# A change to a kernel

A Trainium2 kernel in raw Bass for eight cores. Each change is traced through the code before it is run; then its result is given, and at the end why.

## The inputs

From the reference program:

~~~python
kernel_name = 'mk_adaln_d1_jaxref_2048_d534ad'
def setup_inputs(seed: int = 0):
    np.random.seed(seed)
    _w = jnp.asarray
    def _L0_attn_setup():
        import jax, jax.numpy as jnp
        import numpy as np
        B, S, DIM = (2, 2048, 2048)
        NUM_HEADS, HEAD_DIM, KV_PER = (16, 128, 1)
        NUM_KV = NUM_HEADS * KV_PER
        QKV_OUT = (NUM_HEADS + 2 * NUM_KV) * HEAD_DIM
        key = jax.random.key(seed)
        k1, k2, k3 = jax.random.split(key, 3)
        x = jax.random.normal(k1, (B, S, DIM), dtype=jnp.float32)
        w_qkv = jax.random.normal(k2, (DIM, QKV_OUT), dtype=jnp.float32) * DIM ** (-0.5)
        w_out = jax.random.normal(k3, (NUM_HEADS * HEAD_DIM, DIM), dtype=jnp.float32) * (NUM_HEADS * HEAD_DIM) ** (-0.5)
        return {'x': x, 'w_qkv': w_qkv, 'w_out': w_out}
    _L0_attn_in = _L0_attn_setup()
    def _L0_ffn_setup():
        import jax, jax.numpy as jnp
        import numpy as np
        BLOCK_SIZE = 128
        TOP_K = 16
        key = jax.random.key(seed)
        ks = jax.random.split(key, 6)
        B, S, D = (4, 2048, 2048)
        I, R, NB = (8192, 128, 64)
        s = lambda k, shape, fan_in: jax.random.normal(k, shape, jnp.float32) * (1.0 / np.sqrt(fan_in))
        return {'x': jax.random.normal(ks[0], (B, S, D), jnp.float32), 'gate_w': s(ks[1], (I, D), D), 'up_w': s(ks[2], (I, D), D), 'down_w': s(ks[3], (D, I), I), 'router_w1': s(ks[4], (R, D), D), 'router_w2': s(ks[5], (NB, R), R)}
    _L0_ffn_in = _L0_ffn_setup()
    _L0_c = _w((lambda *s: np.random.randn(*s).astype(np.float32) * 0.05)(8, 2048))
    _L0_wmod = _w((lambda *s: np.random.randn(*s).astype(np.float32) * 0.05)(2048, 6 * 2048) * (2048 ** -0.5))
    _d = {
        "L0_attn_x": _L0_attn_in["x"],
        "L0_attn_w_qkv": _L0_attn_in["w_qkv"],
        "L0_attn_w_out": _L0_attn_in["w_out"],
        "L0_ffn_gate_w": _L0_ffn_in["gate_w"],
        "L0_ffn_up_w": _L0_ffn_in["up_w"],
        "L0_ffn_down_w": _L0_ffn_in["down_w"],
        "L0_ffn_router_w1": _L0_ffn_in["router_w1"],
        "L0_ffn_router_w2": _L0_ffn_in["router_w2"],
        "L0_c": _L0_c,
        "L0_wmod": _L0_wmod,
    }
    _x0 = _d["L0_attn_x"]
    _d["L0_attn_x"] = jax.random.normal(jax.random.fold_in(jax.random.key(seed), 1), (8, 2048, 2048), dtype=_x0.dtype)
    del _x0
    return _d
~~~

## The kernel

This version passes the check below. Parts that the changes do not touch are left out, as marked.

~~~python
import numpy as np
import concourse.bass as bass
import concourse.mybir as mybir
from concourse.bass_utils import run_bass_kernel_spmd
F32 = mybir.dt.float32
BF16 = mybir.dt.bfloat16
AF = mybir.ActivationFunctionType
OP = mybir.AluOpType
AX = mybir.AxisListType.X
S, D, NT, NDC, H, I, NB = 2048, 2048, 16, 16, 16, 8192, 64
EXP_BIAS = -12.0
QK_SCALE = 1.0 / 128.0 ** 0.5
NSLOT = H * 32
GRP = 8
NGRP = NB // GRP
class Chain:
    def __init__(self, e, sem):
        self.e, self.sem, self.n = e, sem, 0
    def step(self, ins):
        ins.then_inc(self.sem, 1)
        self.n += 1
    def last(self):
        if self.n:
            self.e.wait_ge(self.sem, self.n)
LATE = {450: ("q", 15, 0, 4), 454: ("k", 15, 0, 4), 458: ("k", 15, 1, 4), 462: ("k", 15, 2, 4),
        466: ("k", 15, 3, 8), 474: ("q", 15, 1, 8), 482: ("q", 15, 2, 8), 490: ("q", 15, 3, 8)}
class Fills:
# ... lines 28 to 46 left out
    def take(self):
        self.n += 1
        return self.n - 1
    @staticmethod
    def has_tr(s):
        return s % 8 == 2 and s >= 10
    @staticmethod
    def tr_of(s):
        return (s - 10) // 8
    @staticmethod
    def at(s):
        h, r = divmod(s, 32)
        j = r // 2
        if h >= 14:
            return LATE[s][:3] if s in LATE else None
        if j % 2 == 1:
            return "v", h // 2 + 1, (h % 2) * 8 + j // 2
        j //= 2
        return ("q" if j < 4 else "k"), h + 1, j % 4
    @staticmethod
    def work(s):
        if s < 448:
            return Fills.at(s - s % 2) + (8 * (s % 2), 8 * (s % 2) + 8)
        for s0 in LATE:
            kind, a, b, n = LATE[s0]
            if s0 <= s < s0 + n:
                return kind, a, b, (s - s0) * 16 // n, (s - s0 + 1) * 16 // n
        return None
    @staticmethod
    def piece(s):
        k = {0: 0, 2: 1, 3: 2, 4: 3, 6: 4}.get(s % 8)
        return None if k is None or 5 * (s // 8) + k >= 256 else 5 * (s // 8) + k
    def w_last(self, w):
        return (self.q if w % 2 == 0 else self.k)[w // 2, 3]
FILL = Fills()
def ffn_round(r):
    if r < 9:
        return divmod(r, 3)
    if r < 12:
        return r - 9, 3
    G, q = divmod(r, 32)
    if q < 20:
        return divmod(r, 4)
    strip, b = divmod(q - 20, 3)
    return GRP * G + 5 + b, strip
def down_before(r):
    G, q = divmod(r, 32)
    if q >= 26:
        return ((G, q - 26),)
    if G and q in (1, 2):
        return ((G - 1, q + 5),)
    return ()
def first_dcs(step):
    return range((step - 6) * 8 // 5, (step - 5) * 8 // 5) if step >= 6 else ()
BLOCK_END = {}
for _r in range(4 * NB):
    BLOCK_END[ffn_round(_r)[0]] = _r
def build_nc():
    nc = bass.Bass("TRN2", target_bir_lowering=False)
    x_hbm = nc.dram_tensor("x", [S, D], F32, kind="ExternalInput").ap()
    c_h = nc.dram_tensor("c", [1, D], F32, kind="ExternalInput").ap()
    wmp_h = nc.dram_tensor("wmod_first", [2 * D, D], F32, kind="ExternalInput").ap()
    wmod_h = nc.dram_tensor("wmod", [4 * D, D], F32, kind="ExternalInput").ap()
    wqk_h = nc.dram_tensor("wqk", [H * 2 * 128, D], F32, kind="ExternalInput").ap()
    wv_h = nc.dram_tensor("wv", [8 * 128, 2 * D], F32, kind="ExternalInput").ap()
    wout_h = nc.dram_tensor("w_out", [4 * 128, 8192], F32, kind="ExternalInput").ap()
    wgu_h = nc.dram_tensor("wgu", [I, 2 * D], F32, kind="ExternalInput").ap()
    wd_h = nc.dram_tensor("wd", [I, D], F32, kind="ExternalInput").ap()
    r1_h = nc.dram_tensor("r1T", [128, D], F32, kind="ExternalInput").ap()
    r2_h = nc.dram_tensor("r2T", [128, NB], F32, kind="ExternalInput").ap()
    y_hbm = nc.dram_tensor("y", [S, D], F32, kind="ExternalOutput").ap()
    acc_h = nc.dram_tensor("acc", [S, D], F32, kind="Internal").ap()
    vec_h = nc.dram_tensor("vec", [2, D], F32, kind="Internal").ap()
    maskT_h = nc.dram_tensor("maskT", [NB, S], BF16, kind="Internal").ap()
    def alloc(name, shape, dt):
        return nc.alloc_sbuf_tensor(name, shape, dt).ap()
    g_rows = alloc("g_rows", [32, 128], F32)
    ident = alloc("ident", [128, 128], BF16)
    identf = alloc("identf", [128, 128], F32)
    r2T = alloc("r2T_sb", [128, NB], F32)
    modv = alloc("modv", [128, 96], F32)
# ... lines 128 to 139 left out
    m8 = alloc("m8", [128, 8], F32)
    R1 = alloc("R1", [128, 32768], BF16)
    R2 = alloc("R2", [128, 32768], BF16)
    M = alloc("M", [128, 37952], BF16)
    PS = nc.alloc_psum_tensor("PS", [128, 4096], F32).ap()
    def bank(i):
        return PS[:, 512 * i:512 * (i + 1)]
    def bankb(i):
        return bank(i).bitcast(BF16)
    def mb(byte, n):
        return M[:, byte // 2:byte // 2 + n]
    def mf(byte, n):
        return M[:, byte // 2:byte // 2 + 2 * n].bitcast(F32)
    hT = R1.rearrange("p (s c t) -> p s c t", s=4, c=16)
    combT = R2.rearrange("p (c t) -> p c t", c=16)
    h2T = combT
    x_a = [R2[:, 4096 * j:4096 * (j + 1)].bitcast(F32) for j in range(8)]
    x_a += [R1[:, 24576 + 4096 * j:28672 + 4096 * j].bitcast(F32) for j in range(2)]
    x_a += [mf(59520, 2048), mf(67712, 2048)]
    pt = [mb(2048 * j, 1024) for j in range(2)]
# ... lines 160 to 163 left out
    wqk = [mb(39040 + 4096 * j, 2048).rearrange("p (c j) -> p c j", c=16) for j in range(3)]
    wv = [mb(51328 + 8192 * j, 4096).rearrange("p (c j) -> p c j", c=16) for j in range(2)]
    wm = [mb(67712 + 1024 * j, 512) for j in range(4)]
    silu_rep = mb(71808, 2048)
    wm_p = [mb(4096 + 4096 * j, 2048).rearrange("p (c j) -> p c j", c=16) for j in range(8)]
    c_rep = x_a[4]
    c_rows = parts[0:32, 0:128]
    xs = [mf(b, 2048) for b in (51328, 59520, 4096, 20480, 12288)]
    ga_rep = mf(39040, 2048)
    lo = [mb(47232 + 1024 * j, 512) for j in range(4)]
    f32b = [mf(2048 * j, 512) for j in range(2)]
    r1f = xs[1]
    r1hi = mb(67712, 2048).rearrange("p (c j) -> p c j", c=16)
    r1lo = mb(71808, 2048).rearrange("p (c j) -> p c j", c=16)
    rr = mf(32832, 512)
    lg = mf(34880, 256)
    lz = mf(35904, 64)
    lz2 = mf(36160, 64)
    mask_tm = mb(36416, 256)
    mask_fm = mb(36928, 512)[0:64, :]
    wo = [R1[:, 8192 * j:8192 * (j + 1)].rearrange("p (c j) -> p c j", c=16) for j in range(4)]
    gu = [R1[:, 4096 * j:4096 * (j + 1)].rearrange("p (a c j) -> p a c j", a=2, c=16) for j in range(3)]
    hid = R1[:, 16384:32768].rearrange("p (b t) -> p b t", b=GRP)
    mrep = [mb(39040 + 1024 * j, 512) for j in range(8)]
    sil = [mb(28736 + 1024 * j, 512) for j in range(2)]
    um = [mb(30784 + 1024 * j, 512) for j in range(2)]
    wd = [mb(b + 4096 * j, 2048) for b in (4096, 51328) for j in range(4)]
    ys = [mf(20480, 2048), R1[:, 12288:16384].bitcast(F32), mf(67712, 2048)]
    gb_rep = [mf(0, 1024), mf(47232, 1024)]
    def sem(name):
        return nc.alloc_semaphore(name)
    s_gi, s_mk4 = sem("gp_init"), sem("mask_part")
    s_con, s_one, s_c, s_cc, s_r2 = sem("con"), sem("ones"), sem("c_in"), sem("c_col_in"), sem("r2_in")
    s_dv = sem("dve_step")
    s_silu, s_ct = sem("silu_c"), sem("c_tr")
    s_wmp = [sem(f"wmp_in{j}") for j in range(8)]
    s_wm = [sem(f"wm_in{j}") for j in range(4)]
    s_mod, s_ca1, s_stt = sem("mod"), sem("ca1"), sem("mod_piece")
    s_xa = [sem(f"x_in{j}") for j in range(12)]
    s_var, s_rt, s_ln, s_xh = sem("ln_var"), sem("ln_root"), sem("ln_stat"), sem("xhat")
    s_t, s_ta, s_td = sem("x_tr"), sem("x_ev_act"), sem("x_ev_dve")
    s_wqk = [sem(f"wqk_in{j}") for j in range(3)]
    s_wv = [sem(f"wv_in{j}") for j in range(2)]
    s_u, s_ue = sem("fill_mm"), sem("fill_ev")
    s_s, s_exp, s_pv, s_cst = sem("s_mm"), sem("exp"), sem("pv_mm"), sem("norm")
    s_gc, s_vec, s_ga, s_gb = sem("gate_cols"), sem("vec_out"), sem("ga_in"), sem("gb_in")
    s_cb1 = sem("cb1")
    s_wo = [sem(f"wo_in{j}") for j in range(4)]
    s_r1, s_r1s = sem("r1_in"), sem("r1_split")
    s_op, s_x1 = sem("op_mm"), sem("x1")
    s_xs = [sem(f"xs_in{j}") for j in range(5)]
    s_xo = [sem(f"x1_out{j}") for j in range(5)]
    s_var2, s_rt2, s_ln2, s_xh2 = sem("ln2_var"), sem("ln2_root"), sem("ln2_stat"), sem("xhat2")
    s_t2, s_f, s_hi, s_lo = sem("h2_tr"), sem("h2_f32"), sem("h2_hi"), sem("h2_lo")
    s_z, s_rr, s_lg, s_mk = sem("rz_mm"), sem("rr"), sem("lg_mm"), sem("mask")
    s_mt, s_mf, s_mo = sem("mask_tr"), sem("mask_fm"), sem("mask_out")
    s_mr = [sem(f"mrep_in{j}") for j in range(8)]
    s_gu = [sem(f"gu_in{j}") for j in range(3)]
    s_wd = [sem(f"wd_in{j}") for j in range(8)]
    s_g, s_up, s_si, s_um, s_hid = sem("g_mm"), sem("u_mm"), sem("silu"), sem("um"), sem("hid")
    s_dn, s_y, s_yl = sem("dn_mm"), sem("y_add"), sem("y_last")
    s_yi = [sem(f"y_in{j}") for j in range(3)]
    s_yo = [sem(f"y_out{j}") for j in range(3)]
    def pe_fill(e, u, kind, a, b, first, last):
        dst = bank(6 + u % 2)
        if first == 0:
            if u >= 2:
                e.wait_ge(s_ue, u - 1)
            if kind == "v":
                e.wait_ge(s_wv[a % 2], 16 * (a // 2 + 1))
            else:
                w = 2 * a + (kind == "k")
                e.wait_ge(s_wqk[w % 3], 16 * (w // 3 + 1))
        for dc in range(first, last):
            if kind == "v":
                mm = e.matmul(dst[:, 0:256], hT[:, b // 4, dc, (b % 4) * 128:(b % 4) * 128 + 128], wv[a % 2][:, dc, :],
                              start=(dc == 0), stop=(dc == 15))
            else:
                w = 2 * a + (kind == "k")
                mm = e.matmul(dst, wqk[w % 3][:, dc, :], hT[:, b, dc, :],
                              start=(dc == 0), stop=(dc == 15))
        if last == 16:
            mm.then_inc(s_u, 1)
    def pe_gate_tr(e):
        u = FILL.gate
        e.wait_ge(s_ue, u - 1)
        e.wait_ge(s_gc, 2)
        e.matmul(bank(6 + u % 2)[0:32, 0:128], gcol, identf, start=True, stop=True, is_transpose=True
                 ).then_inc(s_u, 1)
    def pe_head_tr(e, qi):
        u = FILL.tr[qi]
        e.wait_ge(s_ue, u - 1)
        e.wait_ge(s_cst, qi + 1)
        for st in range(4):
            mm = e.matmul(bankb(6 + u % 2)[:, st * 128:(st + 1) * 128],
                          cst[qi % 2][:, st * 128:(st + 1) * 128], ident,
                          start=(st == 0), stop=(st == 3), is_transpose=True)
        mm.then_inc(s_u, 1)
    def pe_x_tr(e, t, strip, dc):
        bk = t % 4 if t >= 48 else t % 2
        if t in (50, 51):
            e.wait_ge(s_ue, 4)
        elif t >= 2:
            back = t - 4 if t >= 52 else t - 2
            e.wait_ge(s_ta if t % 2 == 0 else s_td, back // 2 + 1)
        for k in range(4):
            i = 4 * strip + k
            if dc == 0:
                e.wait_ge(s_xh, i + 1)
            mm = e.matmul(bank(bk)[:, k * 128:(k + 1) * 128], x_a[i % 12][:, dc * 128:(dc + 1) * 128],
                          identf, start=(k == 0), stop=(k == 3), is_transpose=True)
        mm.then_inc(s_t, 1)
    def pe_mod(e, dc):
        if dc >= 2:
            e.wait_ge(s_ca1, dc - 1)
        for half in range(2):
            m = 2 * dc + half
            e.wait_ge(s_wmp[m % 8], 16 * (m // 8 + 1))
            for kc in range(16):
                mm = e.matmul(bank(6 + dc % 2)[:, half:half + 1], wm_p[m % 8][:, kc, :], silu_col[:, kc:kc + 1],
                              start=(half == 0 and kc == 0), stop=(kc == 15), skip_group_check=True)
        mm.then_inc(s_mod, 1)
    def pe_first_fills(e, dc):
        if dc == 0:
            e.wait_ge(s_wv[0], 16)
            e.wait_ge(s_wqk[0], 16)
            e.wait_ge(s_wqk[1], 16)
        e.wait_ge(s_ta if dc % 2 == 0 else s_td, 3 * dc // 2 + 1)
        for k in range(4):
            mm = e.matmul(bank(2 + k // 2)[:, (k % 2) * 256:(k % 2) * 256 + 256],
                          hT[:, 0, dc, k * 128:(k + 1) * 128], wv[0][:, dc, :],
                          start=(dc == 0 and k % 2 == 0), stop=(dc == 15), skip_group_check=True)
            if dc == 15:
                mm.then_inc(s_u, 1)
        for k in range(2):
            mm = e.matmul(bank(4 + k), wqk[k][:, dc, :], hT[:, 0, dc, :], start=(dc == 0), stop=(dc == 15))
            if dc == 15:
                mm.then_inc(s_u, 1)
    def pe_scores(e, s):
        h, r = divmod(s, 32)
        q, g = divmod(r, 8)
        if s >= 2:
            e.wait_ge(s_exp, s - 1)
        if g == 0:
            e.wait_ge(s_ue, FILL.q[h, q] + 1)
        if q == 0 and g % 2 == 0:
            e.wait_ge(s_ue, FILL.k[h, g // 2] + 1)
        for k in range(2):
            t = 2 * g + k
            mm = e.matmul(bank(2 * (s % 2) + k), kT[h % 2][:, t * 128:(t + 1) * 128],
                          qT[h % 2][:, q * 512:(q + 1) * 512], start=True, stop=True)
        mm.then_inc(s_s, 1)
    def pe_values(e, s):
        h, r = divmod(s, 32)
        q, g = divmod(r, 8)
# ... lines 319 to 363 left out
    def pe_logits(e, s):
        e.wait_ge(s_rr, s + 1)
        if s == 0:
            e.wait_ge(s_r2, 16)
            e.wait_ge(s_ue, FILL.n)
        else:
            e.wait_ge(s_mk, s)
        for tt in range(4):
            mm = e.matmul(bank(7)[:, tt * 64:(tt + 1) * 64], rr[:, tt * 128:(tt + 1) * 128], r2T,
                          start=True, stop=True, skip_group_check=True)
        mm.then_inc(s_lg, 1)
    def pe_mask_tr(e, s):
        e.wait_ge(s_mk, s + 1)
        for tt in range(4):
            mm = e.matmul(bankb(6)[0:64, tt * 128:(tt + 1) * 128], mask_tm[:, tt * 64:(tt + 1) * 64], ident,
                          start=(tt == 0), stop=(tt == 3), is_transpose=True)
        mm.then_inc(s_mt, 1)
    def pe_down(e, G, half):
        if G == 0 and half == 0:
            e.wait_ge(s_mf, 4)
        e.wait_ge(s_hid, 32 * G + 23 + 3 * (half // 2))
        for i in range(2 * half, 2 * half + 2):
            for n in range(4):
                k = G * 64 + 4 * i + n
                if k >= 4:
                    e.wait_ge(s_y, k - 3)
                for b in range(GRP):
                    if i == 0 and n == 0:
                        e.wait_ge(s_wd[b], 16 * (G + 1))
                    mm = e.matmul(bank(4 + k % 4), hid[:, b, i * 128:(i + 1) * 128],
                                  wd[b][:, n * 512:(n + 1) * 512], start=(b == 0), stop=(b == GRP - 1))
                mm.then_inc(s_dn, 1)
    def pe(e):
        e.wait_ge(s_con, 4)
        e.wait_ge(s_cc, 32)
        e.matmul(bank(0)[:, 0:32], c_rows, identf[0:32, 0:32], start=True, stop=True, is_transpose=True
                 ).then_inc(s_ct, 1)
        e.wait_ge(s_silu, 1)
        for step in range(NDC):
            pe_mod(e, step)
            for dc in first_dcs(step):
                for strip in range(3):
                    pe_x_tr(e, 3 * dc + strip, strip, dc)
                if dc:
                    pe_first_fills(e, dc - 1)
        pe_first_fills(e, 15)
        e.wait_ge(s_ca1, 16)
        u = 6
        for strip in range(1, 4):
            if strip == 3:
                for dc in range(NDC):
                    pe_x_tr(e, 48 + dc, 3, dc)
            e.wait_ge(s_ta, 32 if strip == 3 else 24)
            e.wait_ge(s_td, 32 if strip == 3 else 24)
            for k in range(4):
                pe_fill(e, u + k, "v", 0, 4 * strip + k, 0, 16)
            pe_fill(e, u + 4, "q", 0, strip, 0, 16)
            pe_fill(e, u + 5, "k", 0, strip, 0, 16)
            u += 6
        e.wait_ge(s_ue, 24)
        e.wait_ge(s_one, 2)
        pe_scores(e, 0)
        for s in range(NSLOT):
            if s + 1 < NSLOT:
                pe_scores(e, s + 1)
            if FILL.has_tr(s):
                pe_head_tr(e, FILL.tr_of(s))
            if s == 448:
                pe_gate_tr(e)
            f = FILL.work(s)
            if f:
                kind, a, b, first, last = f
# ... lines 436 to 438 left out
        for i in range(NT):
            for n in range(4):
# ... lines 441 to 454 left out
                if i >= 4:
# ... lines 456 to 461 left out
                    if i % 4 == 1 and n == 3:
                        pe_mask_tr(e, s)
        for G in range(NGRP):
            for r in range(32 * G, 32 * G + 32):
                for d in down_before(r):
# ... lines 467 to 470 left out
                else:
                    e.wait_ge(s_si, r - 1)
                e.wait_ge(s_gu[b % 3], 16 * (b // 3 + 1))
                e.wait_ge(s_hi, 16 * (strip + 1))
                for dc in range(16):
# ... lines 476 to 483 left out
                for dc in range(16):
                    mm = e.matmul(bank(2 * (r % 2) + 1), gu[b % 3][:, 1, dc, :],
                                  h2T[:, dc, strip * 512:(strip + 1) * 512],
                                  start=(dc == 0), stop=(dc == 15))
                mm.then_inc(s_up, 1)
                if 1 <= r <= 4:
                    for dc in range(4 * r - 4, 4 * r):
# ... lines 491 to 493 left out
                if r == 6:
                    pe_mask_tr(e, 3)
        pe_down(e, NGRP - 1, 6)
        pe_down(e, NGRP - 1, 7)
    def act_root(e, i, var, root):
        o = 8 * (i % 2)
        e.wait_ge(var, i + 1)
        e.activation(lnt[:, o + 1:o + 2], lnt[:, o:o + 1], AF.Sqrt).then_inc(root, 1)
    def act_xhat(e, i):
        if i in (0, 12):
            act_root(e, i, s_var, s_rt)
        if i not in (11, 15):
            act_root(e, i + 1, s_var, s_rt)
        e.wait_ge(s_ln, i + 1)
        e.activation(x_a[i % 12], x_a[i % 12], AF.Identity, scale=rstd[:, i:i + 1], bias=nmr[:, i:i + 1]
                     ).then_inc(s_xh, 1)
    def act_x_ev(e, t, strip, dc):
        e.wait_ge(s_t, t + 1)
        e.wait_ge(s_ca1, dc + 1)
        e.activation(hT[:, strip, dc, :], bank(t % 4 if t >= 48 else t % 2), AF.Identity,
                     scale=ca1[:, dc:dc + 1], bias=modv[:, dc:dc + 1]).then_inc(s_ta, 1)
    def act_fill_ev(e, strip, j):
        u = 6 * strip + j
        e.wait_ge(s_u, u + 1 if strip else (2, 2, 4, 4, 5, 6)[j])
        if strip:
            src = bank(6 + u % 2)
        else:
            src = bank((2, 2, 3, 3, 4, 5)[j])[:, 256 * (j % 2) if j < 4 else 0:]
        if j < 4:
            e.activation(vv[0][:, 4 * strip + j, :, 0:128], src[:, 0:256].rearrange("p (a c) -> p a c", a=2),
                         AF.Copy).then_inc(s_ue, 1)
        else:
            dst = (qT if j == 4 else kT)[0]
            e.activation(dst[:, strip * 512:(strip + 1) * 512], src, AF.Copy).then_inc(s_ue, 1)
    def act_xhat2(e, i):
        e.wait_ge(s_ln2, i + 1)
        e.wait_ge(s_xo[i % 5], 16 * (i // 5 + 1))
        e.activation(xs[i % 5], xs[i % 5], AF.Identity, scale=rstd[:, i:i + 1], bias=nmr[:, i:i + 1]
                     ).then_inc(s_xh2, 1)
    def act_hi(e, s, dc):
        t = 16 * s + dc
        e.wait_ge(s_t2, t + 1)
        if t >= 2:
            e.wait_ge(s_lo, t - 1)
        else:
            e.wait_ge(s_cb1, 1)
        e.activation(f32b[t % 2], bank(4 + t % 2), AF.Identity, scale=cb1[:, dc:dc + 1],
                     bias=modv[:, 48 + dc:49 + dc]).then_inc(s_f, 1)
        e.activation(h2T[:, dc, s * 512:(s + 1) * 512], bank(4 + t % 2), AF.Identity,
                     scale=cb1[:, dc:dc + 1], bias=modv[:, 48 + dc:49 + dc]).then_inc(s_hi, 1)
    def act_rr(e, s):
        e.wait_ge(s_z, 16 * (s + 1))
        if s:
            e.wait_ge(s_lg, s)
        e.activation(rr, bank(6), AF.Silu).then_inc(s_rr, 1)
    def act(e):
        e.wait_ge(s_ct, 1)
        e.activation(silu_col, bank(0)[:, 0:16], AF.Silu).then_inc(s_silu, 1)
        for i in range(12):
            act_xhat(e, i)
        for t in range(0, 48, 2):
            act_x_ev(e, t, t % 3, t // 3)
        for j in range(6):
            act_fill_ev(e, 0, j)
        for j in range(4):
            act_fill_ev(e, 1, j)
        act_xhat(e, 12)
        act_fill_ev(e, 1, 4)
        act_xhat(e, 13)
        act_fill_ev(e, 1, 5)
        act_fill_ev(e, 2, 0)
        act_fill_ev(e, 2, 1)
        act_xhat(e, 14)
        act_fill_ev(e, 2, 2)
        act_fill_ev(e, 2, 3)
        act_xhat(e, 15)
        act_fill_ev(e, 2, 4)
        act_fill_ev(e, 2, 5)
        for dc in range(0, 16, 2):
            act_x_ev(e, 48 + dc, 3, dc)
        for j in range(6):
            act_fill_ev(e, 3, j)
        e.wait_ge(s_c, 16)
        e.activation(silu_rep, c_rep, AF.Silu).then_inc(s_silu, 1)
        for s in range(NSLOT):
            e.wait_ge(s_s, s + 1)
            if s >= 2:
                e.wait_ge(s_pv, s - 1)
            else:
                e.wait_ge(s_con, 5)
            e.activation(pt[s % 2], PS[:, 1024 * (s % 2):1024 * (s % 2) + 1024], AF.Exp,
                         bias=gtmp[:, 31:32], scale=QK_SCALE).then_inc(s_exp, 1)
        for i in range(NT):
            if i >= 4 and i % 4 == 0:
                for dc in range(16):
                    act_hi(e, i // 4 - 1, dc)
            act_root(e, i, s_var2, s_rt2)
            if i >= 4 and i % 4 == 0:
                act_rr(e, i // 4 - 1)
            act_xhat2(e, i)
        for r in range(4 * NB):
            if 2 <= r <= 5:
                for dc in range(4 * r - 8, 4 * r - 4):
                    act_hi(e, 3, dc)
            if r == 5:
                act_rr(e, 3)
            e.wait_ge(s_g, r + 1)
            if r >= 2:
                e.wait_ge(s_hid, r - 1)
            e.activation(sil[r % 2], bank(2 * (r % 2)), AF.Silu).then_inc(s_si, 1)
    def dve_var(e, c, i, done):
        c.last()
        c.step(e.bn_aggr(mv[:, 2 * i:2 * i + 2], bnst))
        c.last()
        o = 8 * (i % 2)
        e.tensor_scalar(lnt[:, o:o + 1], mv[:, 2 * i + 1:2 * i + 2], 1e-5, None, OP.add).then_inc(done, 1)
    def dve_rstd(e, c, i, var, root, done):
        ve, sd, r0, a, b = (lnt[:, 8 * (i % 2) + j:8 * (i % 2) + j + 1] for j in range(5))
        e.wait_ge(root, i + 1)
        c.step(e.reciprocal(r0, sd))
        c.last()
        e.wait_ge(var, i + 1)
        c.step(e.scalar_tensor_tensor(a, r0, r0, ve, OP.mult, OP.mult))
        c.last()
        c.step(e.tensor_scalar(b, a, -0.5, 1.5, OP.mult, OP.add))
        c.last()
        c.step(e.tensor_mul(rstd[:, i:i + 1], r0, b))
        c.last()
        e.scalar_tensor_tensor(nmr[:, i:i + 1], mv[:, 2 * i:2 * i + 1], -1.0, rstd[:, i:i + 1],
                               OP.mult, OP.mult).then_inc(done, 1)
    def dve_stat(e, c, i):
        xt = x_a[i % 12]
        e.wait_ge(s_xa[i % 12], 16 * (i // 12 + 1))
        if i:
            e.wait_ge(s_var, i)
        if i >= 2:
            e.wait_ge(s_ln, i - 1)
        for q in range(4):
            c.step(e.bn_stats(bnst[:, 6 * q:6 * q + 6], xt[:, 512 * q:512 * (q + 1)]))
        dve_var(e, c, i, s_var)
    def dve_x_ev(e, t, strip, dc):
        e.wait_ge(s_t, t + 1)
        e.wait_ge(s_ca1, dc + 1)
        e.tensor_scalar(hT[:, strip, dc, :], bank(t % 4 if t >= 48 else t % 2), ca1[:, dc:dc + 1],
                        modv[:, dc:dc + 1], OP.mult, OP.add).then_inc(s_td, 1)
    def dve_fill_ev(e, u, kind, a, b):
        e.wait_ge(s_u, u + 1)
        src = bank(6 + u % 2)
        if kind == "v":
            e.tensor_copy(vv[a % 2][:, b, :, 0:128], src[:, 0:256].rearrange("p (a c) -> p a c", a=2)
                          ).then_inc(s_ue, 1)
        else:
            dst = (qT if kind == "q" else kT)[a % 2]
            e.tensor_copy(dst[:, b * 512:(b + 1) * 512], src).then_inc(s_ue, 1)
    def dve_head_ev(e, qi):
        u = FILL.tr[qi]
        h, q = divmod(qi, 4)
        e.wait_ge(s_u, u + 1)
        e.tensor_copy(combT[:, h, q * 512:(q + 1) * 512], bankb(6 + u % 2)[:, 0:512]).then_inc(s_ue, 1)
    def dve_norm(e, c, qi):
        acc = PS[:, 2048:3072].rearrange("p (b r) -> p b r", b=2)[:, :, 0:258] \
            .rearrange("p b (a j) -> p b a j", a=2)
        iv = inv4[:, 4 * (qi % 2):4 * (qi % 2) + 4].rearrange("p (b a j) -> p b a j", b=2, a=2)
        e.wait_ge(s_pv, 8 * qi + 8)
        if qi >= 2:
            e.wait_ge(s_u, FILL.tr[qi - 2] + 1)
        c.step(e.reciprocal(iv, acc[:, :, :, 128:129]))
        c.last()
        e.tensor_tensor(cst[qi % 2].rearrange("p (b a j) -> p b a j", b=2, a=2), acc[:, :, :, 0:128],
                        iv.to_broadcast([128, 2, 2, 128]), OP.mult).then_inc(s_cst, 1)
    def dve_gates(e, c, g):
        src = modv[:, 32 + 48 * g:48 + 48 * g]
        ta, tb = gtmp[:, 0:16], gcol[:, 16 * g:16 * g + 16]
        c.last()
        c.step(e.tensor_scalar(ta, src, 0.0, 2.0, OP.is_ge, OP.mult))
        c.step(e.scalar_tensor_tensor(tb, src, -1.0, src, OP.mult, OP.max))
        c.last()
        c.step(e.tensor_scalar(ta, ta, -1.0, None, OP.add))
        c.last()
        e.scalar_tensor_tensor(tb, tb, 0.25, ta, OP.max, OP.mult).then_inc(s_gc, 1)
# ... lines 674 to 688 left out
    def dve_ln2(e, c, i):
        dve_var(e, c, i, s_var2)
        dve_rstd(e, c, i, s_var2, s_rt2, s_ln2)
    def dve_lo(e, s, dc):
        t = 16 * s + dc
        e.wait_ge(s_f, t + 1)
        e.wait_ge(s_hi, t + 1)
        if t >= 4:
            e.wait_ge(s_z, t - 3)
        e.tensor_sub(lo[t % 4], f32b[t % 2], h2T[:, dc, s * 512:(s + 1) * 512]).then_inc(s_lo, 1)
# ... lines 699 to 716 left out
            c.step(e.match_replace(out=lz2, in_to_replace=m8, in_values=lz, imm_value=-1e30))
            c.last()
            e.tensor_tensor(mask_tm[:, tt * 64:(tt + 1) * 64], lgt, lz2, OP.not_equal
                            ).then_inc(s_mk4 if tt < 3 else s_mk, 1)
    def dve_mask_fm(e, s):
        e.wait_ge(s_mt, s + 1)
        if s:
            e.wait_ge(s_mo, 16 * s)
        e.tensor_copy(mask_fm, bankb(6)[0:64, 0:512]).then_inc(s_mf, 1)
    def dve_round(e, r):
        e.wait_ge(s_up, r + 1)
        e.wait_ge(s_mr[r % 8], 16 * (r // 8 + 1))
        b, strip = ffn_round(r)
        if r >= 2:
            e.wait_ge(s_hid, r - 1)
        e.tensor_mul(um[r % 2], bank(2 * (r % 2) + 1), mrep[r % 8]).then_inc(s_um, 1)
        e.wait_ge(s_um, r + 1)
        e.wait_ge(s_si, r + 1)
        if r // 32 and r % 32 < 4:
            e.wait_ge(s_dn, 64 * (r // 32) - 48 + 16 * strip)
        e.tensor_mul(hid[:, b % GRP, strip * 512:(strip + 1) * 512], um[r % 2], sil[r % 2]
                     ).then_inc(s_hid, 1)
    def dve_down(e, c, G, half):
        if G == 0 and half == 0:
            e.wait_ge(s_gb, 32)
        for i in range(2 * half, 2 * half + 2):
            k0 = G * 16 + i
            yt = ys[k0 % 3]
            e.wait_ge(s_yi[k0 % 3], 16 * (k0 // 3 + 1))
            for n in range(4):
                k = 4 * k0 + n
                bk = bank(4 + k % 4)
                e.wait_ge(s_dn, k + 1)
                c.step(e.tensor_mul(bk, bk, gb_rep[n // 2][:, (n % 2) * 512:(n % 2) * 512 + 512]))
                c.last()
                yn = yt[:, n * 512:(n + 1) * 512]
                e.tensor_add(yn, bk, yn).then_inc(s_y, 1)
    def dve(e):
        c = Chain(e, s_dv)
        e.memset(gtmp[:, 31:32], EXP_BIAS).then_inc(s_con, 1)
        for step in range(NDC):
            for i in (2 * step, 2 * step + 1) if step < 6 else ():
                dve_stat(e, c, i)
                if i:
                    dve_rstd(e, c, i - 1, s_var, s_rt, s_ln)
            if step == 5:
                dve_rstd(e, c, 11, s_var, s_rt, s_ln)
            src = bank(6 + step % 2)
            e.wait_ge(s_mod, step + 1)
            c.step(e.tensor_copy(modv[:, step:step + 1], src[:, 0:1]))
            e.tensor_scalar(ca1[:, step:step + 1], src[:, 1:2], 1.0, None, OP.add).then_inc(s_ca1, 1)
            c.last()
            for dc in first_dcs(step):
                for t in range(3 * dc, 3 * dc + 3):
                    if t % 2 == 1:
                        dve_x_ev(e, t, t % 3, dc)
        e.memset(vv[0][:, :, :, 128:129], 1.0).then_inc(s_one, 1)
        e.memset(vv[1][:, :, :, 128:129], 1.0).then_inc(s_one, 1)
        e.wait_ge(s_one, 2)
        for i in range(12, 16):
            dve_stat(e, c, i)
            if i > 12:
                dve_rstd(e, c, i - 1, s_var, s_rt, s_ln)
        dve_rstd(e, c, 15, s_var, s_rt, s_ln)
        for dc in range(1, 16, 2):
            dve_x_ev(e, 48 + dc, 3, dc)
        e.wait_ge(s_silu, 2)
        for s in range(NSLOT):
            if s % 2 == 1:
                f = FILL.work(s)
                if f and f[4] == 16:
                    kind, a, b = f[:3]
                    tile = {"v": FILL.v, "q": FILL.q, "k": FILL.k}[kind][a, b]
                    dve_fill_ev(e, tile, kind, a, b)
            if s == 449:
                e.wait_ge(s_u, FILL.gate + 1)
                e.tensor_copy(g_rows, bank(6 + FILL.gate % 2)[0:32, 0:128]).then_inc(s_ue, 1)
            m = FILL.piece(s)
            if m is not None:
                q = m % 4
                e.wait_ge(s_wm[q], 16 * (m // 4 + 1))
                e.scalar_tensor_tensor(wm[q], wm[q], 1.0, silu_rep[:, q * 512:(q + 1) * 512],
                                       OP.mult, OP.mult, accum_out=parts[:, m:m + 1]).then_inc(s_stt, 1)
# ... lines 800 to 823 left out
        for i in range(NT):
# ... lines 825 to 833 left out
            if i >= 5 and i % 4 == 1:
                dve_mask_fm(e, i // 4 - 1)
        for G in range(NGRP):
            for r in range(32 * G, 32 * G + 32):
                for d in down_before(r):
# ... lines 839 to 844 left out
                if 1 <= r <= 4:
                    for dc in range(4 * r - 4, 4 * r):
                        dve_lo(e, 3, dc)
        dve_down(e, c, NGRP - 1, 6)
        dve_down(e, c, NGRP - 1, 7)
    def sp_x2(e, i):
        if i >= 5:
            e.wait_ge(s_t2, 16 * ((i - 5) // 4 + 1))
        e.dma_start(xs[i % 5], x_hbm[i * 128:(i + 1) * 128, :]).then_inc(s_xs[i % 5], 16)
    def sp_mask(e, r):
        b, strip = ffn_round(r)
        if r >= 8:
            e.wait_ge(s_hid, r - 7)
        e.dma_start(mrep[r % 8], maskT_h[b:b + 1, strip * 512:(strip + 1) * 512].broadcast_to([128, 512])
                    ).then_inc(s_mr[r % 8], 16)
    def sp_y_load(e, k):
        i = k % 16
        if k >= 3:
            e.wait_ge(s_yo[k % 3], 16 * (k // 3))
        if k >= 16:
            e.wait_ge(s_yo[(k - 16) % 3], 16 * ((k - 16) // 3 + 1))
        e.dma_start(ys[k % 3], acc_h[i * 128:(i + 1) * 128, :]).then_inc(s_yi[k % 3], 16)
    def sp_mask_out(e, s):
        e.wait_ge(s_mf, s + 1)
        e.dma_start(maskT_h[:, s * 512:(s + 1) * 512], mask_fm).then_inc(s_mo, 16)
    def sp(e):
        for j in range(2):
            e.dma_start(c_rows[16 * j:16 * j + 16, :], c_h.rearrange("a (k p) -> (a k) p", p=128)
                        ).then_inc(s_cc, 16)
        e.dma_start(r2T, r2_h).then_inc(s_r2, 16)
        for i in range(16):
            if i == 12:
                e.wait_ge(s_t, 46)
            e.dma_start(x_a[i % 12], x_hbm[i * 128:(i + 1) * 128, :]).then_inc(s_xa[i % 12], 16)
        e.wait_ge(s_t, 48)
        e.dma_start(c_rep, c_h.broadcast_to([128, D])).then_inc(s_c, 16)
        e.wait_ge(s_u, FILL.v[7, 15] + 1)
        e.dma_start(r1f, r1_h).then_inc(s_r1, 16)
        sp_x2(e, 0)
        e.wait_ge(s_ue, FILL.gate + 1)
        e.dma_start(vec_h.rearrange("a (k p) -> (a k) p", p=128), g_rows).then_inc(s_vec, 16)
        e.wait_ge(s_pv, 448)
        sp_x2(e, 3)
        e.wait_ge(s_r1s, 8)
        sp_x2(e, 1)
        e.wait_ge(s_s, 480)
        sp_x2(e, 2)
        e.wait_ge(s_u, FILL.q[15, 3] + 1)
        e.wait_ge(s_vec, 16)
        e.dma_start(ga_rep, vec_h[0:1, :].broadcast_to([128, D])).then_inc(s_ga, 16)
        e.wait_ge(s_s, 512)
        sp_x2(e, 4)
        for i in range(NT):
            e.wait_ge(s_x1, 4 * (i + 1))
            e.dma_start(acc_h[i * 128:(i + 1) * 128, :], xs[i % 5]).then_inc(s_xo[i % 5], 16)
            if i >= 4 and i % 4 == 0:
                for j in range(i + 1, min(i + 5, NT)):
                    sp_x2(e, j)
            if i >= 5 and i % 4 == 1:
                sp_mask_out(e, i // 4 - 1)
        e.wait_ge(s_mo, 48)
        for r in range(9):
            sp_mask(e, r)
        e.wait_ge(s_vec, 16)
        e.wait_ge(s_z, 64)
        e.wait_ge(s_lo, 64)
        e.wait_ge(s_hi, 64)
        for hf in range(2):
            e.dma_start(gb_rep[hf], vec_h[1:2, hf * 1024:(hf + 1) * 1024].broadcast_to([128, 1024])
                        ).then_inc(s_gb, 16)
        sp_mask_out(e, 3)
        e.wait_ge(s_mo, 64)
        for j in range(5):
            e.wait_ge(s_xo[j], 16 * ((NT - 1 - j) // 5 + 1))
        e.wait_ge(s_t2, 64)
        e.wait_ge(s_op, 64)
        nmask = 9
        for G in range(NGRP):
            for i in range(NT):
                k = G * 16 + i
                ahead = min(32 * G + 34 + i // 2, 4 * NB)
                while nmask < ahead:
                    sp_mask(e, nmask)
                    nmask += 1
                    if nmask == 12:
                        sp_y_load(e, 0)
                        sp_y_load(e, 1)
                if k == 16 * NGRP - 1:
                    break
                e.wait_ge(s_y, 4 * (k + 1))
                dst = acc_h if G < NGRP - 1 else y_hbm
                e.dma_start(dst[i * 128:(i + 1) * 128, :], ys[k % 3]).then_inc(s_yo[k % 3], 16)
                if k + 2 < 16 * NGRP:
                    sp_y_load(e, k + 2)
        k = 16 * NGRP - 1
        for n in range(4):
            e.wait_ge(s_y, 4 * k + n + 1)
            e.dma_start(y_hbm[15 * 128:, n * 512:(n + 1) * 512], ys[k % 3][:, n * 512:(n + 1) * 512]
                        ).then_inc(s_yl, 16)
        for j in range(3):
            e.wait_ge(s_yo[j], 16 * len([k for k in range(16 * NGRP - 1) if k % 3 == j]))
        e.wait_ge(s_yl, 64)
    def gp_wqk(e, w):
        if w >= 3:
            e.wait_ge(s_u, FILL.w_last(w - 3) + 1)
        e.dma_start(wqk[w % 3].rearrange("p c j -> p (c j)"), wqk_h[w * 128:(w + 1) * 128, :]
                    ).then_inc(s_wqk[w % 3], 16)
    def gp_wv(e, p):
        if p >= 2:
            e.wait_ge(s_u, FILL.v[p - 2, 15] + 1)
        e.dma_start(wv[p % 2].rearrange("p c j -> p (c j)"), wv_h[p * 128:(p + 1) * 128, :]
                    ).then_inc(s_wv[p % 2], 16)
    def gp_wm(e, m):
        if m >= 4:
            e.wait_ge(s_stt, m - 3)
        j, q = divmod(m, 4)
        e.dma_start(wm[m % 4], wmod_h[j * 128:(j + 1) * 128, q * 512:(q + 1) * 512]).then_inc(s_wm[m % 4], 16)
    def gp_gu(e, b):
        if b >= 3:
            e.wait_ge(s_up, BLOCK_END[b - 3] + 1)
        e.dma_start(gu[b % 3].rearrange("p a c j -> p (a c j)"), wgu_h[b * 128:(b + 1) * 128, :]
                    ).then_inc(s_gu[b % 3], 16)
    def gp(e):
        e.memset(ident, 0.0).then_inc(s_gi, 1)
        e.memset(identf, 0.0).then_inc(s_gi, 1)
        e.wait_ge(s_gi, 2)
        e.affine_select(out=ident, in_=ident, compare_op=OP.not_equal, fill=1.0, base=0,
                        pattern=[[-1, 128]], channel_multiplier=1).then_inc(s_con, 2)
        e.affine_select(out=identf, in_=identf, compare_op=OP.not_equal, fill=1.0, base=0,
                        pattern=[[-1, 128]], channel_multiplier=1).then_inc(s_con, 2)
        for m in range(32):
            if m >= 8:
                e.wait_ge(s_mod, (m - 8) // 2 + 1)
            dc, half = divmod(m, 2)
            n = 16 * half + dc
            e.dma_start(wm_p[m % 8].rearrange("p c j -> p (c j)"), wmp_h[n * 128:(n + 1) * 128, :]
                        ).then_inc(s_wmp[m % 8], 16)
            if m == 11:
                gp_wv(e, 0)
                gp_wqk(e, 0)
                gp_wqk(e, 1)
        e.wait_ge(s_xa[1], 32)
        gp_wqk(e, 2)
        e.wait_ge(s_xa[3], 32)
        e.wait_ge(s_t, 48)
        for m in range(4):
            gp_wm(e, m)
        gp_wv(e, 1)
        for s in range(NSLOT):
            if s % 16 == 0 and s // 16 + 3 < 31:
                gp_wqk(e, s // 16 + 3)
            if s == 436:
                gp_wqk(e, 31)
            if s % 64 == 0 and s // 64 + 2 < 8:
                gp_wv(e, s // 64 + 2)
            m = FILL.piece(s)
            if m is not None and m + 4 < 256:
                gp_wm(e, m + 4)
        for n in range(4):
            e.wait_ge(s_u, (FILL.k[15, 0] if n == 0 else FILL.q[15, n]) + 1)
            e.dma_start(wo[n].rearrange("p c j -> p (c j)"), wout_h[n * 128:(n + 1) * 128, :]
                        ).then_inc(s_wo[n], 16)
        e.wait_ge(s_op, 61)
        gp_gu(e, 0)
        e.wait_ge(s_op, 62)
        gp_gu(e, 1)
        gp_gu(e, 2)
        for b in range(NB):
            G, j = divmod(b, GRP)
            if j == 0:
                if G:
                    e.wait_ge(s_dn, 64 * G)
                else:
                    e.wait_ge(s_t2, 64)
            if j < 4:
                for jj in (2 * j, 2 * j + 1):
                    e.dma_start(wd[jj], wd_h[(GRP * G + jj) * 128:(GRP * G + jj + 1) * 128, :]
                                ).then_inc(s_wd[jj], 16)
            if b + 3 < NB:
                gp_gu(e, b + 3)
    with nc.Block() as block:
        @block.tensor
        def _(e):
            pe(e)
        @block.scalar
        def _(e):
            act(e)
        @block.vector
        def _(e):
            dve(e)
        @block.sync
        def _(e):
            sp(e)
        @block.gpsimd
        def _(e):
            gp(e)
    return nc
_CACHE = {}
def _get_nc():
    if "nc" not in _CACHE:
        _CACHE["nc"] = build_nc()
    return _CACHE["nc"]
def kernel(**inputs):
    nc = _get_nc()
    def arr(name):
        return np.asarray(inputs[name], dtype=np.float32)
    x = np.ascontiguousarray(arr("L0_attn_x"))
    c_all = np.ascontiguousarray(arr("L0_c"))
# ... lines 1053 to 1077 left out
    res = run_bass_kernel_spmd(nc, per_core, core_ids=list(range(8)))
    return np.stack([res.results[i]["y"] for i in range(8)], axis=0)
~~~

## The check

Each version is built for the chip and then run in the instruction-level simulator with its race detector on. The run must end, and the outputs must be finite and agree with the reference within bounds. A version can fail by a data race, a semaphore race, a deadlock, NaN or inf, wrong values, a read of memory that it has not written, or a refusal by the build. The simulator fills memory that was never written with NaN and refuses most reads of bytes that still belong to an earlier tile.

## Change 1, to the kernel above

~~~diff
--- before.py
+++ after.py
@@ -96,8 +96,17 @@
     if G and q in (1, 2):
         return ((G - 1, q + 5),)
     return ()
-def first_dcs(step):
-    return range((step - 6) * 8 // 5, (step - 5) * 8 // 5) if step >= 6 else ()
+def turns(step):
+    out = [(0, dc) for dc in (range(3) if step == 2 else (step,) if step > 2 else ())]
+    out += [(1, dc) for dc in (range(3) if step == 4 else (3, 4, 5) if step == 5 else (step,) if step > 5 else ())]
+    out += [(2, dc) for dc in ((2 * step - 12, 2 * step - 11) if 6 <= step < 12 else (step,) if step >= 12 else ())]
+    return out
+def first_fills(step):
+    return (2 * step - 12, 2 * step - 11) if 6 <= step < 11 else (step - 1,) if step >= 11 else ()
+TURN = {}
+for _step in range(NDC):
+    for _sd in turns(_step):
+        TURN[_sd] = len(TURN)
 BLOCK_END = {}
 for _r in range(4 * NB):
     BLOCK_END[ffn_round(_r)[0]] = _r
@@ -188,6 +197,7 @@
     sil = [mb(28736 + 1024 * j, 512) for j in range(2)]
     um = [mb(30784 + 1024 * j, 512) for j in range(2)]
     wd = [mb(b + 4096 * j, 2048) for b in (4096, 51328) for j in range(4)]
+    yx = [R1[:, 4096 * j:4096 * j + 4096].bitcast(F32) for j in (1, 2)]
     ys = [mf(20480, 2048), R1[:, 12288:16384].bitcast(F32), mf(67712, 2048)]
     gb_rep = [mf(0, 1024), mf(47232, 1024)]
     def sem(name):
@@ -224,6 +234,7 @@
     s_dn, s_y, s_yl = sem("dn_mm"), sem("y_add"), sem("y_last")
     s_yi = [sem(f"y_in{j}") for j in range(3)]
     s_yo = [sem(f"y_out{j}") for j in range(3)]
+    s_yx = [sem(f"y_in_last{j}") for j in range(2)]
     def pe_fill(e, u, kind, a, b, first, last):
         dst = bank(6 + u % 2)
         if first == 0:
@@ -288,7 +299,8 @@
             e.wait_ge(s_wv[0], 16)
             e.wait_ge(s_wqk[0], 16)
             e.wait_ge(s_wqk[1], 16)
-        e.wait_ge(s_ta if dc % 2 == 0 else s_td, 3 * dc // 2 + 1)
+        t = TURN[0, dc]
+        e.wait_ge(s_ta if t % 2 == 0 else s_td, t // 2 + 1)
         for k in range(4):
             mm = e.matmul(bank(2 + k // 2)[:, (k % 2) * 256:(k % 2) * 256 + 256],
                           hT[:, 0, dc, k * 128:(k + 1) * 128], wv[0][:, dc, :],
@@ -401,11 +413,10 @@
         e.wait_ge(s_silu, 1)
         for step in range(NDC):
             pe_mod(e, step)
-            for dc in first_dcs(step):
-                for strip in range(3):
-                    pe_x_tr(e, 3 * dc + strip, strip, dc)
-                if dc:
-                    pe_first_fills(e, dc - 1)
+            for strip, dc in turns(step):
+                pe_x_tr(e, TURN[strip, dc], strip, dc)
+            for dc in first_fills(step):
+                pe_first_fills(e, dc)
         pe_first_fills(e, 15)
         e.wait_ge(s_ca1, 16)
         u = 6
@@ -549,25 +560,26 @@
     def act(e):
         e.wait_ge(s_ct, 1)
         e.activation(silu_col, bank(0)[:, 0:16], AF.Silu).then_inc(s_silu, 1)
-        for i in range(12):
-            act_xhat(e, i)
-        for t in range(0, 48, 2):
-            act_x_ev(e, t, t % 3, t // 3)
+        for step in range(NDC):
+            for strip, dc in turns(step):
+                if TURN[strip, dc] % 2 == 0:
+                    act_x_ev(e, TURN[strip, dc], strip, dc)
+            if step < 6:
+                act_xhat(e, 2 * step)
+                act_xhat(e, 2 * step + 1)
         for j in range(6):
             act_fill_ev(e, 0, j)
-        for j in range(4):
+        for j in range(5):
             act_fill_ev(e, 1, j)
         act_xhat(e, 12)
-        act_fill_ev(e, 1, 4)
+        act_fill_ev(e, 1, 5)
         act_xhat(e, 13)
-        act_fill_ev(e, 1, 5)
-        act_fill_ev(e, 2, 0)
-        act_fill_ev(e, 2, 1)
+        for j in range(3):
+            act_fill_ev(e, 2, j)
         act_xhat(e, 14)
-        act_fill_ev(e, 2, 2)
         act_fill_ev(e, 2, 3)
+        act_fill_ev(e, 2, 4)
         act_xhat(e, 15)
-        act_fill_ev(e, 2, 4)
         act_fill_ev(e, 2, 5)
         for dc in range(0, 16, 2):
             act_x_ev(e, 48 + dc, 3, dc)
@@ -741,8 +753,12 @@
             e.wait_ge(s_gb, 32)
         for i in range(2 * half, 2 * half + 2):
             k0 = G * 16 + i
-            yt = ys[k0 % 3]
-            e.wait_ge(s_yi[k0 % 3], 16 * (k0 // 3 + 1))
+            if k0 < 126:
+                yt = ys[k0 % 3]
+                e.wait_ge(s_yi[k0 % 3], 16 * (k0 // 3 + 1))
+            else:
+                yt = yx[k0 - 126]
+                e.wait_ge(s_yx[k0 - 126], 16)
             for n in range(4):
                 k = 4 * k0 + n
                 bk = bank(4 + k % 4)
@@ -766,10 +782,9 @@
             c.step(e.tensor_copy(modv[:, step:step + 1], src[:, 0:1]))
             e.tensor_scalar(ca1[:, step:step + 1], src[:, 1:2], 1.0, None, OP.add).then_inc(s_ca1, 1)
             c.last()
-            for dc in first_dcs(step):
-                for t in range(3 * dc, 3 * dc + 3):
-                    if t % 2 == 1:
-                        dve_x_ev(e, t, t % 3, dc)
+            for strip, dc in turns(step):
+                if TURN[strip, dc] % 2 == 1:
+                    dve_x_ev(e, TURN[strip, dc], strip, dc)
         e.memset(vv[0][:, :, :, 128:129], 1.0).then_inc(s_one, 1)
         e.memset(vv[1][:, :, :, 128:129], 1.0).then_inc(s_one, 1)
         e.wait_ge(s_one, 2)
@@ -874,7 +889,7 @@
         e.dma_start(r2T, r2_h).then_inc(s_r2, 16)
         for i in range(16):
             if i == 12:
-                e.wait_ge(s_t, 46)
+                e.wait_ge(s_t, TURN[0, 15] + 1)
             e.dma_start(x_a[i % 12], x_hbm[i * 128:(i + 1) * 128, :]).then_inc(s_xa[i % 12], 16)
         e.wait_ge(s_t, 48)
         e.dma_start(c_rep, c_h.broadcast_to([128, D])).then_inc(s_c, 16)
@@ -929,21 +944,27 @@
                     if nmask == 12:
                         sp_y_load(e, 0)
                         sp_y_load(e, 1)
-                if k == 16 * NGRP - 1:
+                if k == 126:
                     break
                 e.wait_ge(s_y, 4 * (k + 1))
                 dst = acc_h if G < NGRP - 1 else y_hbm
                 e.dma_start(dst[i * 128:(i + 1) * 128, :], ys[k % 3]).then_inc(s_yo[k % 3], 16)
-                if k + 2 < 16 * NGRP:
+                if k + 2 < 126:
                     sp_y_load(e, k + 2)
-        k = 16 * NGRP - 1
+                if k == 123:
+                    for j in range(2):
+                        e.wait_ge(s_up, 254 + j)
+                        e.wait_ge(s_yo[(110 + j) % 3], 16 * ((110 + j) // 3 + 1))
+                        e.dma_start(yx[j], acc_h[(14 + j) * 128:(15 + j) * 128, :]).then_inc(s_yx[j], 16)
+        e.wait_ge(s_y, 4 * 127)
+        e.dma_start(y_hbm[14 * 128:15 * 128, :], yx[0]).then_inc(s_yl, 16)
         for n in range(4):
-            e.wait_ge(s_y, 4 * k + n + 1)
-            e.dma_start(y_hbm[15 * 128:, n * 512:(n + 1) * 512], ys[k % 3][:, n * 512:(n + 1) * 512]
+            e.wait_ge(s_y, 4 * 127 + n + 1)
+            e.dma_start(y_hbm[15 * 128:, n * 512:(n + 1) * 512], yx[1][:, n * 512:(n + 1) * 512]
                         ).then_inc(s_yl, 16)
         for j in range(3):
-            e.wait_ge(s_yo[j], 16 * len([k for k in range(16 * NGRP - 1) if k % 3 == j]))
-        e.wait_ge(s_yl, 64)
+            e.wait_ge(s_yo[j], 16 * 42)
+        e.wait_ge(s_yl, 80)
     def gp_wqk(e, w):
         if w >= 3:
             e.wait_ge(s_u, FILL.w_last(w - 3) + 1)
@@ -983,9 +1004,8 @@
                 gp_wv(e, 0)
                 gp_wqk(e, 0)
                 gp_wqk(e, 1)
-        e.wait_ge(s_xa[1], 32)
+        e.wait_ge(s_xa[3], 32)
         gp_wqk(e, 2)
-        e.wait_ge(s_xa[3], 32)
         e.wait_ge(s_t, 48)
         for m in range(4):
             gp_wm(e, m)
@@ -1007,6 +1027,7 @@
         e.wait_ge(s_op, 61)
         gp_gu(e, 0)
         e.wait_ge(s_op, 62)
+        e.wait_ge(s_gu[0], 16)
         gp_gu(e, 1)
         gp_gu(e, 2)
         for b in range(NB):
~~~

### Trace

1. Hunks in diff order.
   - `first_dcs` is replaced by `turns`, `first_fills` and the table `TURN`, which numbers (strip, dc) pairs.
   - `yx`, two fp32 tiles in R1 at elements 4096 to 12287, and `s_yx`, two semaphores, are added.
   - `pe_first_fills` waits on `s_ta`/`s_td` by `TURN[0, dc]`. The `pe` loop follows `turns` and `first_fills` (banks 0 to 5).
   - `act` interleaves `act_x_ev` with `act_xhat` by step. The later fill evacuations move around xhat 12 to 15.
   - `dve_down` reads `yx` for k0 = 126 and 127. The `dve` loop follows `turns`.
   - `sp` changes the wait before x tile 12, loads `yx`, and stores the last two rows on `s_yl` (total 80).
   - `gp` moves `s_xa[3]` ahead of `gp_wqk(e, 2)` and adds a wait on `s_gu[0]`.

2. `TURN` by hand.
   - Step 2 gives (0,0),(0,1),(0,2) = 0..2, and step 3 gives (0,3) = 3.
   - Step 4 gives (0,4) = 4 and (1,0..2) = 5..7. Step 5 gives (0,5) = 8 and (1,3),(1,4),(1,5) = 9..11.
   - Step 6 gives (0,6) = 12, (1,6) = 13, (2,0) = 14, (2,1) = 15. Steps 7 to 11 add four each, 16..35. Steps 12 to 15 add three each, 36..47.
   - The total is 48, each pair once, and (0,15) = 45.
   - `first_fills` gives 0,1 at step 6 through 8,9 at step 10, then 10 through 14. The trailing call does 15, so each dc comes once and in order.

3. Transpose banks. Turn t uses bank t % 2 and waits for the evacuation of t - 2 through `s_ta` or `s_td` at `(t - 2) // 2 + 1`. Even turns belong to ACT and odd turns to DVE, and both engines walk `turns` in the same order, so the nth count is the nth even or odd turn. For t = 6 the wait is `s_ta` >= 3, meaning turns 0, 2 and 4. For t = 47 it is `s_td` >= 23, meaning turn 45. The banks are ordered.

4. Can a strip be transposed before its xhat tiles? `pe_x_tr` waits on `s_xh` only at `dc == 0`, and (0,0), (1,0) and (2,0) each come first in their strip. The waits end at 4, 8 and 12, so no tile is read early. Whether those counts can be reached depends on the ACT order, which needs a hand run against DVE.

5. Steps 0 to 2.
   - ACT does xhat 0 to 3 in steps 0 and 1. `act_xhat(i)` first issues root i + 1, which waits `s_var` >= i + 2.
   - Thus xhat(3) needs `s_var` >= 5, from `dve_stat(4)` at the head of DVE step 2, before any evacuation. That is reachable.
   - In step 2 PE waits `s_xh` >= 4, which is met. ACT evacuates turn 0 (`s_ca1` >= 1) and turn 2 (`s_ca1` >= 3). The third `s_ca1` comes in DVE step 2 after `dve_rstd(4)`, which needs root 4, already issued by xhat(3). This closes.

6. Steps 3 and 4.
   - ACT xhat(5) issues root 6 after `s_var` >= 7, from DVE step 3, stat 6. DVE step 3 ends with rstd(6), needing root 6. ACT step 3 has only turn 3, which is odd, so it evacuates nothing there. It does xhat 6 and 7, and xhat(7) issues root 8 once stat 8 of DVE step 4 is done.
   - In step 4 ACT first waits `s_ca1` >= 5 for turn 4. DVE reaches that after rstd(8), needing `s_rt` >= 9. Roots 0 to 8 are nine increments, all issued by the end of xhat(7). This is met too.
   - The pattern is that on entering step n, ACT has issued roots through 2n, and DVE before `s_ca1` n + 1 needs root 2n.

7. Does step 5 keep that pattern? DVE runs stat 10, rstd 9, stat 11 and rstd 10, and then the extra line `if step == 5: dve_rstd(e, c, 11, s_var, s_rt, s_ln)`. Its first wait is `e.wait_ge(root, i + 1)`, so `s_rt` >= 12. Only after it come `e.wait_ge(s_mod, step + 1)` and the sixth `s_ca1` increment.
   - Root 11 is issued only in `act_xhat(e, 10)`, through `act_root(e, i + 1, ...)`. With root 0 and roots 1 to 10 from xhat 0 to 9, `s_rt` stands at 11 when ACT leaves step 4.

8. What does ACT do first in step 5? The new loop runs `for strip, dc in turns(step)` before `if step < 6: act_xhat(e, 2 * step)`. The first turn is (0,5), `TURN` 8, even, so `act_x_ev(e, 8, 0, 5)` is issued. It waits `s_t` >= 9 and then `e.wait_ge(s_ca1, dc + 1)`, that is 6.
   - PE can supply `s_t` = 9: `pe_mod(5)` needs `s_ca1` >= 4, and turn 8 needs `s_ta` >= 4 from turn 6, done in step 4.
   - `s_ca1` = 6 comes from DVE step 5, after rstd(11). Rstd(11) waits for root 11. Root 11 stands behind this evacuation in ACT's own stream.

9. Is there any escape from the cycle? `s_ca1` is incremented only by the `tensor_scalar` in the DVE loop, once per step, so it stops at 5. `s_rt` is incremented only by `act_root` on ACT and stops at 11. The Trainium skill's PSUM page states the ScalarE and VectorE queues are strict FIFO, so neither stream can pass its blocked wait. In the earlier code all twelve xhats preceded every evacuation, so root 11 never stood behind a wait for `s_ca1` in ACT's own stream. The cycle does not depend on timing.

10. Remaining places, briefly.
   - `sp` waits `s_t` >= 46 before x tile 12. Tiles 12 to 15 reuse `x_a[0..3]`, read last by turn 45, so that holds.
   - `yx` occupies gu slots 1 and 2. Blocks 61 and 62 use slots 1 and 2, and block 63 uses slot 0. Rounds for G = 7 place strip 0 to 2 of blocks 61 to 63 at the end, and `BLOCK_END` for 61, 62 and 63 is 249, 252 and 255. `s_up` >= 254 and 255 cover the reads of both slots.
   - `yx` rows 14 and 15 are read after acc rows 110 and 111 are stored: slots 2 and 0, counts 37 and 38.
   - `s_yl` gets 16 + 64 = 80, and `s_yo` 42 stores per slot over k = 0..125.
   - The `gp` waits on `s_xa[3]` and `s_gu[0]` use increments from queues that do not depend on the waiter.

11. Weighing. The tail hunks show no fault in printed lines, and nothing found in steps 0 to 4 races. The first failure is the two-engine cycle at step 5: ACT holds `s_ca1` >= 6 at turn 8 while DVE holds `s_rt` >= 12 in `dve_rstd(11)`. PE, SP and GP then stall behind them. It occurs on every schedule and before any output is written, so the forecast is a deadlock.

Verdict before the run: it deadlocks (chance of passing: 2 in 100).

### Result

The version deadlocked.

~~~text
DeadlockException: Deadlock detected!
simulate(): machine quiescent with 5 timeline(s) still parked — deadlock:
  Core 0: ACT waits for DVE, DVE waits for ACT.
  Core 0: ACT is stuck at I-28160 (EventSemaphore, just before kernel.py:524): ca1 (Sem123) is 5 and must be >= 6. DVE I-31262 (TensorScalarPtr, kernel.py:783) would add 1, but comes 13 instructions after I-31249, where DVE is stuck; 10 more instructions would add to it.
  Core 0: DVE is stuck at I-31249 (EventSemaphore, just before kernel.py:625): ln_root (Sem138) is 11 and must be >= 12. ACT I-28166 (Activation, kernel.py:512) would add 1, but comes 6 instructions after I-28160, where ACT is stuck; 4 more instructions would add to it.
  Core 0: SP is stuck at I-38060 (EventSemaphore, just before kernel.py:893): x_tr (Sem141) is 10 and must be >= 46. PE I-318 (Matmult, kernel.py:284) would add 1, but comes 4 instructions after I-314, where PE is stuck; 53 more instructions would add to it.
  Core 0: PE is stuck at I-314 (EventSemaphore, just before kernel.py:284): x_ev_act (Sem142) is 4 and must be >= 5. ACT I-28161 (Activation, kernel.py:524) would add 1, but comes 1 instruction after I-28160, where ACT is stuck; 27 more instructions would add to it.
  Core 0: PL is stuck at I-39341 (EventSemaphore, just before kernel.py:1001): mod (Sem122) is 6 and must be >= 7. PE I-358 (Matmult, kernel.py:294) would add 1, but comes 44 instructions after I-314, where PE is stuck; 9 more instructions would add to it.
~~~

## Trying a fix

Steps 7 to 9 of the trace found this cycle: ACT at `ca1` 5 of 6 before turn 8, DVE at `ln_root` 11 of 12 in `dve_rstd` for tile 11. A repair must raise `s_ca1` before waiting for root 11. Moving all xhats ahead of ACT's turns would not do: xhat 5 would need stat 6 behind DVE's turn 1, while ACT's turn 0 stood behind xhat 5.

~~~diff
--- before.py
+++ after.py
@@ -776,6 +776,4 @@
                 if i:
                     dve_rstd(e, c, i - 1, s_var, s_rt, s_ln)
-            if step == 5:
-                dve_rstd(e, c, 11, s_var, s_rt, s_ln)
             src = bank(6 + step % 2)
             e.wait_ge(s_mod, step + 1)
@@ -786,4 +784,6 @@
                 if TURN[strip, dc] % 2 == 1:
                     dve_x_ev(e, TURN[strip, dc], strip, dc)
+            if step == 5:
+                dve_rstd(e, c, 11, s_var, s_rt, s_ln)
         e.memset(vv[0][:, :, :, 128:129], 1.0).then_inc(s_one, 1)
         e.memset(vv[1][:, :, :, 128:129], 1.0).then_inc(s_one, 1)
~~~

DVE now raises `s_ca1` to 6 after `dve_rstd` 10, whose root xhat 9 issued. ACT passes turns 8 and 10 and issues root 11; DVE finishes turns 9 and 11, then supplies `s_ln` 12 for xhat 11. PE needs that only at turn 14. No count changes, and the `lnt` reuse for tiles 12 and 13 is still ordered by `s_ln`. The remaining risk is a fault in the tail or in left-out lines that the deadlock hid. Chance of passing: 88 in 100.

The patched version passed the check.

The pass confirms that the step 5 cycle is gone and nothing else trips the check (not run on a chip). The patch cures it and keeps the whole change; tile 11's `rstd` and `nmr` now follow turns 9 and 11, while `dve_stat` 11 stays ahead of them. No printed place needs the same mend. The hunks, the tail's included, are unproven singly.

In the text before the patch, "xhat 5 would need stat 6 behind DVE's turn 1" blocks nothing: PE's turn 1 waits for no evacuation. With all xhats first, xhat 7 needs stat 8, which stands behind DVE's turn 3; PE reaches turn 3 only after turn 2, which waits for ACT's evacuation of turn 0, behind xhat 7.

"A repair must raise `s_ca1` before waiting for root 11" is too strict. ACT could instead issue `act_xhat` 10, and with it root 11, ahead of turn 8: stats 10 and 11 and `dve_rstd` 10 precede every DVE wait of step 5 that needs ACT's turns 8 and 10 (not run).

## Why change 1 failed

The rule comes from the code: a wait can end only if enough increments for its count do not lie behind a wait that it holds up itself. In step 5 each engine held the other's increment behind its own wait.

The kernel before change 1 has the same `if step == 5` line on DVE. There `act_xhat` 0 to 11 all preceded any `act_x_ev`, so none of roots 0 to 11 stood behind a wait for `s_ca1`.

A chip would be expected to hang as well: ScalarE and VectorE queues are strict FIFO by the Trainium skill's PSUM page, and its page on debugging hangs names unsatisfiable semaphore waits as a cause (not run).

The trace in hindsight. The trace's forecast was right. Steps 7 and 8 decided it; the 11 roots issued and five `s_ca1` increments recount exactly.

Step 10 is false in four places. "strip 0 to 2 of blocks 61 to 63": `divmod(q - 20, 3)` over q = 20 to 31 gives strips 0 to 3. "249, 252 and 255": `BLOCK_END` is 253, 254 and 255, so `s_up` >= 254 and 255 still cover slots 1 and 2. "queues that do not depend on the waiter": `s_gu[0]` is raised by gp's own earlier `gp_gu(e, 0)`. "acc rows 110 and 111": these are the stores k = 110 and 111, which write row tiles 14 and 15 of `acc_h`.

Step 6, "DVE step 3 ends with rstd(6)": `s_ca1` and turn 3's evacuation follow.

The failing run confirms that PE, SP and GP stall and never reached the tail. The patched version keeps the tail unchanged and passed with it.

To carry over. When one engine's loop is re-interleaved by step, list for each step what each of its waits needs and what the partner engine must receive before supplying it, with special attention to extra calls such as the `dve_rstd` of step 5 that breaks the regular pattern.
